# A change to a kernel

A Trainium2 kernel in raw Bass. Each change is traced through the code before it is run; then its result is given, and at the end why.

## The inputs

From the reference program:

~~~python
kernel_name = 'mk_flamingo_gated_d1_seqx_r2_573eb0'
~~~

The reference program's inputs, by name, type and shape:

~~~text
x: float32 [16, 512, 1024]
ctx_2048: float32 [16, 512, 1024]
g_xattn: float32 [1]
g_ffn: float32 [1]
L0_xattn_ssm_kernel: float32 [64, 1024]
L0_xattn_D: float32 [64]
L0_ffn_gate_w: float32 [1024, 7]
L0_ffn_expert_bias: float32 [7]
L0_ffn_shared_w1: float32 [1, 1024, 1024]
L0_ffn_shared_w2: float32 [1, 512, 1024]
L0_ffn_routed_w1: float32 [7, 1024, 1024]
L0_ffn_routed_w2: float32 [7, 512, 1024]
~~~

## The kernel

This version passes the check below. Parts that the changes do not touch are left out, as marked.

~~~python
import math
import numpy as np
import concourse.bass as bass
from concourse import mybir
from contextlib import ExitStack
F32 = mybir.dt.float32
F32R = mybir.dt.float32r
I32 = mybir.dt.int32
ALU = mybir.AluOpType
ACT = mybir.ActivationFunctionType
AX = mybir.AxisListType
P = 128
BANK = 512
HD = 8
PAIRS = HD * (HD + 1) // 2
EPS = 1e-5
LN = slice(0, 2)
# ... lines 18 to 25 left out
    def sem(self, name):
        return self.ctx.enter_context(self.nc.semaphore(f"{self.tag}_{name}"))
# ... lines 28 to 32 left out
def prepare_filters(nc, ssm_kernel, D, filt_hi, filt_lo, z_d, out):
    H, L = ssm_kernel.shape
# ... lines 35 to 62 left out
            nc.vector.tensor_tensor(full[:, P - 1:P], full[:, P - 1:P], d[:, :], ALU.add).then_inc(tapped, 1)
            dve.wait_ge(tapped, 1)
            nc.vector.tensor_copy(hi[:, :], full[:, :]).then_inc(rounded, 1)
            dve.wait_ge(rounded, 1)
            nc.vector.tensor_tensor(lo[:, :], full[:, :], hi[:, :].bitcast(F32), ALU.subtract).then_inc(split, 1)
def gated_conv(nc, x, xT, cT, g_xattn, gate_w, expert_bias, filt_hi, filt_lo, z_d, zT_d, logit_d, out):
    B, S, L = x.shape
    H = S // HD
    NT = L // P
    G = NT // 2
# ... lines 73 to 79 stand in the diff
    def toeplitz(filt):
        return bass.AP(filt.tensor, 0, [[PAD, H], [1, P], [1, L]])
    t_hi, t_lo = toeplitz(filt_hi), toeplitz(filt_lo)
    with ExitStack() as ctx:
        m = Pool(nc, ctx, "att")
        xn = m.sb("xn", [P, L])
        kT = m.sb("kT", [P, NT, B, HD])
        qT = [m.sb(f"qT{u}", [P, NT, B, HD]) for u in range(2)]
        kv = m.sb("kv", [P, G, B, PAIRS])
        kv_hi = [m.sb(f"kv_hi{u}", [P, NT, B, PAIRS], F32R) for u in range(2)]
        kv_lo = [m.sb(f"kv_lo{u}", [P, NT, B, PAIRS], F32R) for u in range(2)]
        tz_hi = [m.sb(f"tz_hi{u}", [P, L], F32R) for u in range(2)]
        tz_lo = [m.sb(f"tz_lo{u}", [P, L], F32R) for u in range(2)]
        y = [m.sb(f"y{u}", [P, NT, B, PAIRS]) for u in range(2)]
        prod = m.sb("prod", [P, G * B, HD, HD])
        oT = m.sb("oT", [P, NT, B * HD])
# ... lines 96 to 122 left out
        xn_in, kT_in = m.sem("xn_in"), m.sem("kT_in")
        xT_in = [m.sem(f"xT_in{u}") for u in range(2)]
        rT_in = [m.sem(f"rT_in{u}") for u in range(2)]
        tz_in = [m.sem(f"tz_in{u}") for u in range(2)]
        z_out, x1_out, l_out = m.sem("z_out"), m.sem("x1_out"), m.sem("l_out")
        zT_out = [m.sem(f"zT_out{u}") for u in range(2)]
        o_turned = m.sem("o_turned")
        y_done = m.sem("y_done")
        l_done = m.sem("l_done")
        spread_done = [m.sem(f"spread_done{k}") for k in range(2)]
        spread_set = [m.sem(f"spread_set{k}") for k in range(2)]
        y_set = m.sem("y_set")
        hi_set = m.sem("hi_set")
# ... lines 136 to 141 stand in the diff
        zT_set = m.sem("zT_set")
        lo_set = m.sem("lo_set")
        told = [m.sem(f"told{k}") for k in range(2)]
        multiplied = m.sem("multiplied")
        first_set = m.sem("first_set")
        summed = m.sem("summed")
        x1_set = m.sem("x1_set")
        x1T_set = m.sem("x1T_set")
        l_set = m.sem("l_set")
        ROOT = 3
        block = ctx.enter_context(nc.Block())
        def keys_of(half):
            return slice((1 - half) * G, (2 - half) * G)
        def wait(eng, sem, value):
            if not (isinstance(value, int) and value <= 0):
                eng.wait_ge(sem, value)
# ... lines 158 to 165 left out
            step(H - 1, 1, False, True, True, True)
        def uses(n, u):
            return 8 * (n - u) + 16
        @block.sync
        def _(sp):
            sp.dma_start(gw[:, :, :], gate_w.rearrange("(c p) e -> p c e", p=P)).then_inc(const, 16)
            sp.dma_start(bias[:, :], expert_bias.rearrange("(a e) -> a e", a=1).to_broadcast([P, E])).then_inc(const, 16)
            sp.dma_start(g[:, :], g_xattn.rearrange("(a e) -> a e", a=1).to_broadcast([P, 1])).then_inc(const, 16)
            def load_stats(h):
# ... lines 175 to 181 stand in the diff
                sp.dma_start(qT[u][:, :, :, :].rearrange("p t b i -> p t (b i)"), xT[h]).then_inc(xT_in[u], 16)
            def load_filter(h, u):
                wait(sp, y_done, NT * (h - 1))
                sp.dma_start(tz_hi[u][:, :].bitcast(F32), t_hi[h]).then_inc(tz_in[u], 16)
                sp.dma_start(tz_lo[u][:, :].bitcast(F32), t_lo[h]).then_inc(tz_in[u], 16)
            def load_residual_T(h, u):
                if not (isinstance(h, int) and h < 2):
                    sp.wait_ge(zT_out[u], uses(h - 2, u))
                    sp.sem_inc(passed, 1)
# ... lines 191 to 205 left out
            def step(h, u, ahead, back, back2, back3):
                if ahead:
                    load_filter(h + 1, 1 - u)
                load_queries(h, u)
                if ahead:
# ... lines 211 to 215 left out
                if not (isinstance(h, int) and h >= H - 2):
# ... lines 217 to 238 left out
        def _(pool):
# ... lines 240 to 244 left out
            def roots(k, h):
# ... lines 246 to 249 left out
                wait(pool, diag_set[k], 2 * h)
                if k == 1:
                    wait(pool, z_set, h)
                link(nc.gpsimd.tensor_tensor(root[k][:, 0:1], mv[k][:, 1:2], eps[:, :], ALU.add), 1)
                link(nc.gpsimd.tensor_tensor(root[k][:, 0:1], root[k][:, 0:1], minus_half[:, :], ALU.pow), 2)
                link(nc.gpsimd.tensor_tensor(root[k][:, 1:2], mv[k][:, 0:1], root[k][:, 0:1], ALU.mult), 3)
            def pairs(h, half):
                pool.wait_ge(kT_in, 16 * h + 16)
                wait(pool, lo_set, 2 * h + half)
# ... lines 259 to 267 stand in the diff
                for n, op in enumerate((ALU.mult, ALU.subtract)):
                    nc.gpsimd.tensor_tensor(t, t, spread[k][:, n:n + 1, :].to_broadcast([P, NT, P]), op).then_inc(done, 1)
                    pool.wait_ge(done, 2 * h + (n + 1))
            def queries(h, u):
                pool.wait_ge(xT_in[u], uses(h, u))
                normalise(qT[u][:, :, :, :].rearrange("p t b i -> p t (b i)"), 0, q_set, h)
            def first_terms(h, u, half):
                pool.wait_ge(y_set, NT * h + G * (half + 1))
# ... lines 276 to 284 stand in the diff
                normalise(zT[u][:, :, :], 1, zT_set, h)
            pairs(0, 0)
            pairs(0, 1)
            pairs(1, 0)
            def step(h, u, ahead, back, back2, back3):
                roots(0, h)
                if back:
                    first_terms(h - 1, 1 - u, 1)
                if ahead:
# ... lines 294 to 299 left out
                if not (isinstance(h, int) and h >= H - 2):
# ... lines 301 to 308 left out
        def _(act):
# ... lines 310 to 312 left out
            def spread_out(k, h):
                act.wait_ge(spread_done[k], h + 1)
                if k == 0:
                    wait(act, q_set, 2 * h)
                else:
                    wait(act, zT_set, 2 * h)
                nc.scalar.activation(spread[k][:, :, :], psB[:, k, :].rearrange("p (n r) -> p n r", n=2),
                                     ACT.Copy).then_inc(spread_set[k], 1)
            def diagonals(k, h):
                act.wait_ge(rooted[k], ROOT * h + ROOT)
                wait(act, spread_done[k], h)
                for n in range(2):
                    nc.scalar.activation(diag[k][:, n, :], ident[:, :], ACT.Identity,
                                         scale=root[k][:, n:n + 1]).then_inc(diag_set[k], 1)
            def normal(h):
                act.wait_ge(rooted[1], ROOT * h + 3)
                nc.scalar.activation(minus[:, :], root[1][:, 1:2], ACT.Copy, scale=-1.0).then_inc(minus_set, 1)
                act.wait_ge(minus_set, h + 1)
                wait(act, z_out, 16 * h)
                nc.scalar.activation(z[:, :], x1[:, :], ACT.Identity, bias=minus[:, 0:1],
                                     scale=root[1][:, 0:1]).then_inc(z_set, 1)
            def rows(h):
# ... lines 335 to 342 stand in the diff
            def conv_out(h, u, a):
                act.wait_ge(y_done, NT * h + a + 1)
                if a == 0:
                    wait(act, multiplied, 2 * (h - 1))
# ... lines 347 to 355 stand in the diff
                    high(h + 1, 1 - u, 0)
                conv_out(h, u, 2)
                if back2:
                    rows(h - 2)
# ... lines 360 to 365 stand in the diff
                    normal(h - 2)
                if ahead:
                    high(h + 1, 1 - u, 1)
                conv_out(h, u, 5)
                if back2:
                    spread_out(1, h - 2)
                for a in range(6, NT):
                    conv_out(h, u, a)
            steady(act, step)
# ... lines 375 to 383 left out
        def _(dve):
            def tell(k, h, src):
                wait(dve, rooted[k], ROOT * h)
                for c in range(2):
                    nc.vector.bn_stats(stats[k][:, c, :], src[:, c * (L // 2):(c + 1) * (L // 2)]).then_inc(told[k], 1)
# ... lines 389 to 394 left out
            def low(h, u, half):
                dve.wait_ge(hi_set, 2 * h + half + 1)
                nc.vector.tensor_tensor(kv_lo[u][:, keys_of(half)].rearrange("p t b i -> p (t b i)"),
                                        kv[:, :, :, :].rearrange("p t b i -> p (t b i)"),
                                        kv_hi[u][:, keys_of(half)].rearrange("p t b i -> p (t b i)").bitcast(F32),
                                        ALU.subtract).then_inc(lo_set, 1)
            def combine(h, u, half):
                dve.wait_ge(y_set, NT * h + G * (half + 1))
                dve.wait_ge(q_set, 2 * h + 2)
# ... lines 404 to 416 stand in the diff
                wait(dve, x1T_set, h)
                nc.vector.tensor_reduce(oT[:, half * G:(half + 1) * G, :].rearrange("p t (b j) -> p (t b) j", j=HD),
                                        prod[:, :, :, :], AX.X, ALU.add).then_inc(summed, 1)
            def residual(h, u):
                dve.wait_ge(summed, 2 * h + 2)
                dve.wait_ge(rT_in[u], uses(h, u))
                nc.vector.scalar_tensor_tensor(out=zT[u][:, :, :].rearrange("p t n -> p (t n)"),
                                               in0=oT[:, :, :].rearrange("p t n -> p (t n)"), scalar=tg[:, 0:1],
                                               in1=zT[u][:, :, :].rearrange("p t n -> p (t n)"),
                                               op0=ALU.mult, op1=ALU.add).then_inc(x1T_set, 1)
# ... lines 427 to 437 left out
            def step(h, u, ahead, back, back2, back3):
                if back:
                    combine(h - 1, 1 - u, 0)
                if ahead:
# ... lines 442 to 446 left out
                if ahead:
# ... lines 448 to 450 left out
                if ahead:
# ... lines 452 to 464 left out
        def _(pe):
            def conv(h, u, tiles):
                for a in tiles:
                    if a == 0:
                        pe.wait_ge(hi_set, 2 * h + 1)
                        pe.wait_ge(lo_set, 2 * h + 1)
                        pe.wait_ge(tz_in[u], 2 * uses(h, u))
                    if a == G:
                        pe.wait_ge(hi_set, 2 * h + 2)
                        pe.wait_ge(lo_set, 2 * h + 2)
                    wait(pe, y_set, NT * h + a - 1)
                    for c in range(a + 1):
                        for half in range(2):
                            acc = psY[a % 2][:, half, 0:NB * PAIRS]
                            d = (a - c) * P
                            hi = kv_hi[u][:, NT - 1 - c, half * NB:(half + 1) * NB, :].rearrange("p b i -> p (b i)")
                            lo = kv_lo[u][:, NT - 1 - c, half * NB:(half + 1) * NB, :].rearrange("p b i -> p (b i)")
                            nc.tensor.matmul(acc, tz_hi[u][:, d:d + P], hi, start=(c == 0), stop=False)
                            nc.tensor.matmul(acc, tz_hi[u][:, d:d + P], lo, start=False, stop=False)
                            last = nc.tensor.matmul(acc, tz_lo[u][:, d:d + P], hi, start=False, stop=(c == a))
                    last.then_inc(y_done, 1)
            def spread_in(k, h, other=0):
                pe.wait_ge(diag_set[k], 2 * h + 2)
                wait(pe, spread_set[k], h)
                wait(pe, spread_set[1 - k], h - 2 if k == 0 else other or h + 3)
                nc.tensor.matmul(psB[:, k, :], ones[:, :], diag[k][:, :, :].rearrange("p n r -> p (n r)"),
                                 start=True, stop=True).then_inc(spread_done[k], 1)
            def turn_x1(h, u):
                pe.wait_ge(x1T_set, h + 1)
                wait(pe, x1_set, h)
                for t in range(NT):
                    last = nc.tensor.transpose(psO[:, t * P:(t + 1) * P], zT[u][:, t, :], ident[:, :])
                last.then_inc(o_turned, 1)
            def logits(h, u):
                pe.wait_ge(zT_set, 2 * h + 2)
                wait(pe, l_set, h)
                for t in range(NT):
                    last = nc.tensor.matmul(psL[:, 0:E], zT[u][:, t, :], gw[:, t, :], start=(t == 0), stop=(t == NT - 1))
                last.then_inc(l_done, 1)
# ... lines 504 to 506 left out
            def step(h, u, ahead, back, back2, back3):
# ... lines 508 to 527 left out
def experts(nc, zT_d, z_d, logit_d, list_d, g_ffn, shared_w1, shared_w2, routed_w1, routed_w2, out,
            capacity, slots, H):
    D, F2 = shared_w1.shape[1:]
    F = F2 // 2
    E = routed_w1.shape[0]
    C, FC = D // P, F // P
    GE = 5
    M = slots // (2 * GE)
    TILES = E * 2 * GE
    GS = H // 2
    HALF = D // 2
    B = P // HD
    T = B * H * HD
    S = H * HD
# ... lines 542 to 545 left out
    assert slots == 2 * GE * M and M <= P and HALF <= BANK and GS % 2 == 0 and GS > GR + 4 and E % 2 == 1
    assert (BITS - FIRST) % 8 == 0 and E * H <= BANK
    o_rows = out[0:T, :].rearrange("(b h j) l -> h b j l", b=B, j=HD)
    with ExitStack() as ctx:
        m = Pool(nc, ctx, "moe")
        w1h = m.sb("w1h", [P, C, F2], F32R)
        w1l = m.sb("w1l", [P, C, F2], F32R)
        w2h = m.sb("w2h", [P, FC, D], F32R)
        w2l = m.sb("w2l", [P, FC, D], F32R)
        raw = m.sb("raw", [P, C * F2])
        raw1 = raw[:, :].rearrange("p (c f) -> p c f", c=C)
        raw2 = raw[:, 0:FC * D].rearrange("p (c n) -> p c n", c=FC)
        zin = [m.sb(f"zin{t}", [P, D]) for t in range(2)]
        zh = [m.sb(f"zh{u}", [P, C, 2 * P], F32R) for u in range(2)]
        zl = [m.sb(f"zl{u}", [P, C, 2 * P], F32R) for u in range(2)]
        act_s = [m.sb(f"act_s{j}", [P, 2 * P]) for j in range(2)]
        hid = [m.sb(f"hid{j}", [P, 2 * P]) for j in range(2)]
        hh = [m.sb(f"hh{u}", [P, FC, 2 * P], F32R) for u in range(2)]
        hl = [m.sb(f"hl{u}", [P, FC, 2 * P], F32R) for u in range(2)]
# ... lines 565 to 590 left out
        before = m.sb("before", [P, P])
# ... lines 592 to 594 left out
        def carve(area):
            at = [0]
            def piece(*shape):
                n = int(np.prod(shape))
                at[0] += n
                assert at[0] <= area.shape[1]
                flat = area[:, at[0] - n:at[0]]
                return flat if len(shape) == 1 else flat.rearrange("p (a b) -> p a b", a=shape[0])
# ... lines 603 to 608 left out
        late = carve(raw[:, FC * D:])
# ... lines 610 to 616 left out
        psR = psT[:, 1, 0:E * H]
        const = m.sem("const")
        made = m.sem("made")
        gate = m.sem("gate")
        passed = m.sem("passed")
        logit_in = m.sem("logit_in")
        numbered = m.sem("numbered")
        negexp = m.sem("negexp")
        counted = m.sem("counted")
        rdone = m.sem("rdone")
        tallied = m.sem("tallied")
        ranked = m.sem("ranked")
        routed = m.sem("routed")
        w1_in, w2_in = m.sem("w1_in"), m.sem("w2_in")
        w1h_set, w1l_set = m.sem("w1h_set"), m.sem("w1l_set")
        w2h_set, w2l_set = m.sem("w2h_set"), m.sem("w2l_set")
        z_in = [m.sem(f"z_in{t}") for t in range(2)]
        z_got = [m.sem(f"z_got{t}") for t in range(2)]
        z_turned = m.sem("z_turned")
        zh_set, zl_set = m.sem("zh_set"), m.sem("zl_set")
        up = m.sem("up")
        silu = m.sem("silu")
        gated = m.sem("gated")
        hh_set, hl_set = m.sem("hh_set"), m.sem("hl_set")
        down = m.sem("down")
        y_set = m.sem("y_set")
        res_in = [m.sem(f"res_in{t}") for t in range(2)]
# ... lines 644 to 655 left out
        def wait(eng, sem, value):
            if not (isinstance(value, int) and value <= 0):
                eng.wait_ge(sem, value)
        LAST = GS + E * GE
# ... lines 660 to 662 left out
        def schedule(eng, group, after_shared, after):
            group(0, 0, 0, 0, "shared", "shared")
            group(1, 1, 0, 1, "shared", "shared", [None, None, 0, 1])
            group(2, 0, 0, 2, "shared", "shared", [2, 3, 4, 5])
            with eng.Fori(1, SEARCH) as p:
                bit0 = (p - 1) * 8 + FIRST
                group(2 * p + 1, 1, 0, 3, "shared", "shared", [bit0 + j for j in range(4)])
                group(2 * p + 2, 0, 0, 4, "shared", "shared", [bit0 + (4 + j) for j in range(4)])
            group(GR, 1, 0, 3, "shared", "shared", ["compare", "scan ties", "scan ties on", "keep"])
            group(GR + 1, 0, 0, 4, "shared", "shared", ["scan kept", "scan kept on", "number", "first"])
            group(GR + 2, 1, 0, 3, "shared", "shared", ["second", "weigh", "no second", "no first"])
            group(GR + 3, 0, 0, 4, "shared", "shared")
            with eng.Fori(GR // 2 + 2, GS // 2 - 1) as p:
                group(2 * p + 1, 1, 0, 3, "shared", "shared")
                group(2 * p + 2, 0, 0, 4, "shared", "shared")
            group(GS - 1, 1, 0, GS - 1, "shared", "routed")
            after_shared()
            def expert(n, k0, u0, last):
                for i in range(GE):
                    group(k0 + i, (u0 + i) % 2, n, i, "routed", None if last and i == GE - 1 else "routed")
                after(n, k0 + GE - 1, (u0 + GE - 1) % 2, last)
            with eng.Fori(0, E // 2) as q:
# ... lines 685 to 690 stand in the diff
        def _(sp):
# ... lines 692 to 701 stand in the diff
                    wait(sp, zh_set, 2 * k + t - 1)
                    wait(sp, zl_set, 2 * k + t - 1)
                    sp.dma_start(zin[t][:, :], zT_d[2 * k + t].rearrange("p c n -> p (c n)")).then_inc(z_in[t], 16)
            def residual(k):
                for t in range(2):
                    wait(sp, stored[t], 16 * k)
                    sp.dma_start(y[t][:, :], o_rows[2 * k + t]).then_inc(res_in[t], 16)
            def store(k):
                for t in range(2):
                    sp.wait_ge(y_set, 4 * k + 2 * t + 2)
# ... lines 712 to 719 stand in the diff
            load_z(1)
            sp.wait_ge(rdone, SCORE_STEPS)
            residual(0)
            def shared_rows(k):
                load_z(k + 1)
                store(k - 1)
                residual(k)
            with sp.Fori(1, GR + 4) as k:
                shared_rows(k)
            sp.wait_ge(routed, 1)
            load_w1(1, routed_w1[0])
            with sp.Fori(GR + 4, GS - 1) as k:
                shared_rows(k)
            store(GS - 2)
            residual(GS - 1)
            store(GS - 1)
            for t in range(2):
                sp.wait_ge(stored[t], 16 * GS)
# ... lines 738 to 743 left out
        def _(pool):
            for number, pattern, base_, up_ in ((irow, [[0, P]], 0, 1), (icol, [[1, P]], 0, 0),
                                               (itok, [[HD, H]], 0, 1), (iexp, [[slots, E]], 0, 0)):
# ... lines 747 to 751 left out
            pool.wait_ge(routed, 1)
            def scatter_column(h):
                for n in range(2):
# ... lines 755 to 758 left out
                    wait(pool, scattered[1 - n], h * 16 + 16 * n)
# ... lines 760 to 769 left out
            def gather(k):
                r = k - GS
# ... lines 772 to 779 left out
            def scatter(k):
                r = k - GS
# ... lines 782 to 790 left out
            for k in range(GS, GS + 4):
                gather(k)
                if k == GS + 2:
                    for t in range(2):
                        pool.wait_ge(stored[t], 16 * GS)
                if k == GS + 3:
                    scatter(GS)
            with pool.Fori(GS + 1, LAST - 3) as k:
                gather(k + 3)
                scatter(k)
            for k in range(LAST - 3, LAST):
                scatter(k)
        @block.scalar
        def _(act):
            act.wait_ge(const, 16)
            nc.scalar.activation(tg[:, :], g[:, :], ACT.Tanh).then_inc(gate, 1)
            act.wait_ge(logit_in, 16)
# ... lines 808 to 816 stand in the diff
                    wait(act, down, 4 * k)
                nc.scalar.activation(w2h[:, c, :], raw2[:, c, :], ACT.Copy).then_inc(w2h_set, 1)
            def split(k, u, t, kind):
                w = width(kind)
                wait(act, up, FC * (k - 1))
                if kind == "shared":
                    act.wait_ge(z_in[t], 16 * (k + 1))
                    nc.scalar.activation(zh[u][:, :, t * w:(t + 1) * w],
                                         zin[t][:, :].rearrange("p (c n) -> p c n", c=C), ACT.Copy).then_inc(zh_set, 1)
                else:
                    act.wait_ge(z_turned, 2 * (k - GS) + (t + 1))
                    nc.scalar.activation(zh[u][:, :, t * w:(t + 1) * w].rearrange("p (b c) n -> p b c n", b=2),
                                         psT[:, :, 0:C // 2 * w].rearrange("p b (c n) -> p b c n", n=w),
                                         ACT.Copy).then_inc(zh_set, 1)
            def swish(k, j, w):
                act.wait_ge(up, FC * k + (j + 1))
                wait(act, gated, FC * k + (j - 1))
                nc.scalar.activation(act_s[j % 2][:, 0:2 * w], ps1[j % 2][:, 1, 0:2 * w], ACT.Silu).then_inc(silu, 1)
            def high(k, u, j, w):
                act.wait_ge(gated, FC * k + (j + 1))
                wait(act, down, 4 * (k - 1))
                nc.scalar.activation(hh[u][:, j, 0:2 * w], hid[j % 2][:, 0:2 * w], ACT.Copy).then_inc(hh_set, 1)
            def group(k, u, n, i, kind, next_kind, places=()):
                w = width(kind)
# ... lines 841 to 844 left out
                first = isinstance(i, int) and i == 0
# ... lines 846 to 856 left out
                    w2_high(n, 2, k)
                swish(k, 3, w)
                high(k, u, 3, w)
                if first:
                    w2_high(n, 3, k)
            def after_shared():
                act.wait_ge(up, FC * GS)
                w1_high(1)
            def after(n, k, u, last):
# ... lines 866 to 874 stand in the diff
            v = nc.vector
            done = [0]
            def link(ins):
                done[0] += 1
                ins.then_inc(rdone, 1)
                dve.wait_ge(rdone, done[0])
            def make_scores():
                dve.wait_ge(numbered, 4)
                v.memset(ones[:, :], 1.0)
# ... lines 884 to 889 left out
                v.tensor_scalar(spare[:, :], itok[:, 0:1].to_broadcast([P, H]), float(E * slots), None, ALU.add)
# ... lines 891 to 894 left out
                link(v.scalar_tensor_tensor(out=token[:, :], in0=rb[:, 0:H], scalar=float(S - HD),
                                            in1=token[:, :], op0=ALU.mult, op1=ALU.add))
# ... lines 897 to 899 left out
                link(v.tensor_tensor(under[:, :], under[:, :], same[:, :], ALU.mult))
# ... lines 901 to 904 left out
                for d in range(1, E):
                    lower, upper = slice(0, E - d), slice(d, E)
# ... lines 907 to 913 left out
                link(v.tensor_tensor(score[:, :, :], aff[:, :, :], rank, ALU.mult))
# ... lines 915 to 917 left out
            def find_bit(i):
# ... lines 919 to 922 left out
                step(v.tensor_tensor(cmp, score[:, :, :],
                                     cand[:, :].bitcast(F32).unsqueeze(2).to_broadcast([P, E, H]), ALU.is_ge), 2)
# ... lines 925 to 927 left out
                step(v.scalar_tensor_tensor(out=keep[:, :], in0=psC, scalar=float(capacity),
                                            in1=cand[:, :].bitcast(F32), op0=ALU.is_ge, op1=ALU.mult), 4)
# ... lines 930 to 937 left out
            def scan_ends(what):
                link(v.tensor_copy(scan[1], scan[0][:, :, H - 1:H].to_broadcast([P, E, H])))
                v.tensor_tensor(scan[0], scan[0], what, ALU.subtract).then_inc(counted, 1)
            def weigh(which, of, n):
                link(v.tensor_tensor(cmp, of, which.unsqueeze(1).to_broadcast([P, E, H]), ALU.is_equal))
                link(v.tensor_tensor(cmp, cmp, aff[:, :, :], ALU.mult))
                link(v.tensor_tensor(cmp, cmp, slot, ALU.mult))
                link(v.tensor_reduce(weight, cmp.rearrange("p e h -> p h e"), AX.X, ALU.add))
                link(v.tensor_copy(pay[:, :, n, 1].bitcast(F32), weight))
            def replace(which, n):
                link(v.tensor_tensor(gap, spare[:, :], which, ALU.subtract))
                link(v.tensor_tensor(gap, gap, none, ALU.mult))
# ... lines 950 to 955 left out
            def route(step):
                if step is None:
                    return
                if not isinstance(step, str):
                    find_bit(step)
                elif step == "compare":
                    done[0] = SCORE_STEPS + BIT_STEPS * BITS
                    limit = thr[:, :].bitcast(F32).unsqueeze(2).to_broadcast([P, E, H])
# ... lines 964 to 968 left out
                elif step == "scan ties on":
                    dve.wait_ge(tallied, BITS + 1)
                    link(v.tensor_scalar(room[:, :], psC, -1.0, float(capacity), ALU.mult, ALU.add))
                    scan_columns(ties, strides[split_at:])
                    scan_ends(ties)
                elif step == "keep":
                    dve.wait_ge(ranked, 1)
                    link(v.tensor_tensor(cmp, rows, room[:, :].unsqueeze(2).to_broadcast([P, E, H]), ALU.is_lt))
                    link(v.tensor_tensor(cmp, cmp, ties, ALU.mult))
# ... lines 978 to 983 left out
                elif step == "number":
                    dve.wait_ge(ranked, 2)
                    link(v.tensor_tensor(slot_a, rows, base[:, :].unsqueeze(2).to_broadcast([P, E, H]), ALU.add))
                    link(v.tensor_scalar(slot_b, slot_a, -BIG, None, ALU.add))
                    link(v.tensor_tensor(slot_b, slot_b, slot, ALU.mult))
# ... lines 989 to 992 left out
                elif step == "second":
                    link(v.tensor_scalar(slot_a, slot_a, 1.0, None, ALU.add))
                    link(v.tensor_tensor(slot_a, slot_a, slot, ALU.mult))
                    link(v.tensor_reduce(second, slot_a.rearrange("p e h -> p h e"), AX.X, ALU.max))
                elif step == "weigh":
                    weigh(second, slot_a, 1)
                    link(v.tensor_scalar(second, second, -1.0, None, ALU.add))
                elif step == "no second":
                    link(v.tensor_tensor(none, second, first, ALU.is_le))
                    replace(second, 1)
                elif step == "no first":
# ... lines 1004 to 1012 stand in the diff
                nc.vector.tensor_tensor(w2l[:, c, :], raw2[:, c, :], w2h[:, c, :].bitcast(F32),
                                        ALU.subtract).then_inc(w2l_set, 1)
            def split(k, u, t, kind):
                w = width(kind)
                dve.wait_ge(zh_set, 2 * k + (t + 1))
                if kind == "shared":
                    nc.vector.tensor_tensor(zl[u][:, :, t * w:(t + 1) * w],
                                            zin[t][:, :].rearrange("p (c n) -> p c n", c=C),
                                            zh[u][:, :, t * w:(t + 1) * w].bitcast(F32),
                                            ALU.subtract).then_inc(zl_set, 1)
                else:
                    nc.vector.tensor_tensor(zl[u][:, :, t * w:(t + 1) * w].rearrange("p (b c) n -> p b c n", b=2),
                                            psT[:, :, 0:C // 2 * w].rearrange("p b (c n) -> p b c n", n=w),
                                            zh[u][:, :, t * w:(t + 1) * w].rearrange("p (b c) n -> p b c n", b=2).bitcast(F32),
                                            ALU.subtract).then_inc(zl_set, 1)
            def gate_up(k, j, w):
                dve.wait_ge(silu, FC * k + (j + 1))
                wait(dve, hl_set, FC * k + (j - 1))
                nc.vector.tensor_tensor(hid[j % 2][:, 0:2 * w], ps1[j % 2][:, 0, 0:2 * w],
                                        act_s[j % 2][:, 0:2 * w], ALU.mult).then_inc(gated, 1)
            def low(k, u, j, w):
                dve.wait_ge(hh_set, FC * k + (j + 1))
                nc.vector.tensor_tensor(hl[u][:, j, 0:2 * w], hid[j % 2][:, 0:2 * w],
                                        hh[u][:, j, 0:2 * w].bitcast(F32), ALU.subtract).then_inc(hl_set, 1)
            def result(k, t, half, kind):
                dve.wait_ge(down, 4 * k + (2 * t + half + 1))
                cols = slice(half * HALF, (half + 1) * HALF)
                if kind == "shared":
                    dve.wait_ge(res_in[t], 16 * k + 16)
                    nc.vector.scalar_tensor_tensor(out=y[t][:, cols], in0=ps2[t][:, half, 0:HALF], scalar=tg[:, 0:1],
                                                   in1=y[t][:, cols], op0=ALU.mult, op1=ALU.add).then_inc(y_set, 1)
                else:
                    r = k - GS
# ... lines 1046 to 1056 stand in the diff
                first = isinstance(i, int) and i == 0
                for j in range(FC):
                    gate_up(k, j, w)
                    if next_kind and j % 2 == 0:
                        split(k + 1, 1 - u, j // 2, next_kind)
                    low(k, u, j, w)
                    if first:
                        w2_low(n, j)
                    if places:
# ... lines 1066 to 1086 stand in the diff
            def turn(k, t):
                pe.wait_ge(z_got[t], 16 * (k - GS) + 16)
                pe.wait_ge(zh_set, 2 * k + t)
                pe.wait_ge(zl_set, 2 * k + t)
                for c in range(C):
                    cc = c % (C // 2)
                    last = nc.tensor.transpose(psT[:, c // (C // 2), cc * M:(cc + 1) * M],
                                               zin[t][0:M, c * P:(c + 1) * P], ident[0:M, 0:M])
                last.then_inc(z_turned, 1)
            def first_product(k, u, j, w):
# ... lines 1097 to 1103 stand in the diff
                        last = nc.tensor.matmul(acc, w1l[:, c, cols], zh[u][:, c, 0:2 * w],
                                                start=False, stop=(c == C - 1))
                last.then_inc(up, 1)
            def second_product(k, u, w, place=None):
                pe.wait_ge(hh_set, FC * k + FC)
                pe.wait_ge(hl_set, FC * k + FC)
                for t in range(2):
                    rows = slice(t * w, (t + 1) * w)
                    for half in range(2):
                        wait(pe, y_set, 4 * k - 4 + (2 * t + half + 1))
                        acc = ps2[t][0:w, half, 0:HALF]
                        cols = slice(half * HALF, (half + 1) * HALF)
                        for f in range(FC):
                            nc.tensor.matmul(acc, hh[u][:, f, rows], w2h[:, f, cols], start=(f == 0), stop=False)
                            nc.tensor.matmul(acc, hh[u][:, f, rows], w2l[:, f, cols], start=False, stop=False)
                            last = nc.tensor.matmul(acc, hl[u][:, f, rows], w2h[:, f, cols],
                                                    start=False, stop=(f == FC - 1))
                        last.then_inc(down, 1)
# ... lines 1122 to 1125 left out
            def rank_tokens(what):
                def flat(a):
                    return a.rearrange("p e h -> p (e h)")
                nc.tensor.matmul(psR, under[:, :], flat(what), start=True, stop=False)
                nc.tensor.matmul(psR, same[:, :], flat(scan[0]), start=False, stop=False)
                nc.tensor.matmul(psR, before[:, :], flat(scan[1]), start=False, stop=True).then_inc(ranked, 1)
            def sum_partitions(step):
                if step is not None and not isinstance(step, str):
                    pe.wait_ge(counted, step + 1)
                    tally()
                elif step == "compare":
                    pe.wait_ge(counted, BITS + 1)
                    tally()
                elif step == "scan ties on":
                    pe.wait_ge(counted, BITS + 2)
                    rank_tokens(ties)
                elif step == "scan kept on":
                    pe.wait_ge(counted, BITS + 3)
                    rank_tokens(slot)
            def group(k, u, n, i, kind, next_kind, places=()):
# ... lines 1146 to 1157 stand in the diff
                    if next_kind == "routed" and j % 2 == 0:
                        turn(k + 1, j // 2)
                if not (isinstance(i, int) and i == 0):
                    if i == 1:
                        pe.wait_ge(w2h_set, FC * n + FC)
                        pe.wait_ge(w2l_set, FC * n + FC)
                    second_product(k - 1, 1 - u, w, places[FC - 1] if places else None)
            def after_shared():
                second_product(GS - 1, 1, P)
            def after(n, k, u, last):
# ... lines 1168 to 1170 left out
def build(nc, x, xT, cT, g_xattn, g_ffn, ssm_kernel, D, gate_w, expert_bias, shared_w1, shared_w2,
          routed_w1, routed_w2, out):
    B, S, L = x.shape
    H, T, E = S // HD, B * S, gate_w.shape[1]
# ... lines 1175 to 1189 left out
def head_tiles(a):
    B, S, L = a.shape
    return a.reshape(B, S // HD, HD, L // P, P).transpose(1, 4, 3, 0, 2).reshape(S // HD, P, L // P, B * HD)
def kernel(**inputs):
# ... lines 1194 to 1200 left out
    for name in _INS:
        a = np.ascontiguousarray(laid[name])
        arrays[f"in_{name}"] = a
        args.append(nc.dram_tensor(f"in_{name}", a.shape, mybir.dt.from_np(a.dtype), kind="ExternalInput").ap())
    B, S, L = laid["x"].shape
    out = nc.dram_tensor("out_0", (B * S + P, L), F32, kind="ExternalOutput").ap()
    build(nc, *args, out)
    r = run_bass_kernel_spmd(nc, [arrays], core_ids=[0])
    return np.ascontiguousarray(r.results[0]["out_0"][:B * S].reshape(B, S, L))
~~~

## The check

Each version is built for the chip and then run in the instruction-level simulator with its race detector on. The run must end, and the outputs must be finite and agree with the reference within bounds. A version can fail by a data race, a semaphore race, a deadlock, NaN or inf, wrong values, a read of memory that it has not written, or a refusal by the build. The simulator fills memory that was never written with NaN and refuses most reads of bytes that still belong to an earlier tile. The race detector takes semaphore waits and drains, with what follows from them, as order. Queue order serves between TensorE's matmuls and transposes, except in the row-tile case below; on another engine it does not order a compute instruction's write after an earlier compute instruction's read, whatever the distance. It also counts as data races, when nothing orders them, two engines on one PSUM bank and 32-partition quadrant, reads included; two matmuls from different row tiles of one tiling mode into one bank and quadrant; and two Pool instructions in which different Q7 cores both read or both write the same 16 partitions, the cores being counted from each operand's start partition. A wait on an engine's compute instruction covers its earlier compute instructions. Most reads of SBUF or PSUM bytes last written under another tensor's name are refused, padding included.

## Change 1, to the kernel above

~~~diff
--- before.py
+++ after.py
@@ -73,7 +73,7 @@
     E = gate_w.shape[1]
     NB = B // 2
     assert B * HD == P and H % 2 == 0 and H >= 6
-    off = [sum(HD - r for r in range(i)) for i in range(HD)]
+    off = [HD + sum(HD - 1 - r for r in range(i)) for i in range(HD)]
     x_rows = x.rearrange("b (h j) l -> h b j l", j=HD)
     z_rows = z_d[0:B * S, :].rearrange("(b h j) l -> h b j l", b=B, j=HD)
     o_rows = out[0:B * S, :].rearrange("(b h j) l -> h b j l", b=B, j=HD)
@@ -136,6 +136,7 @@
         z_set = m.sem("z_set")
         minus_set = m.sem("minus_set")
         kv_set = m.sem("kv_set")
+        sq_set = m.sem("sq_set")
         rooted = [m.sem(f"rooted{k}") for k in range(2)]
         diag_set = [m.sem(f"diag_set{k}") for k in range(2)]
         q_set = m.sem("q_set")
@@ -175,7 +176,7 @@
                 wait(sp, told[0], 3 * h - 1)
                 sp.dma_start(xn[:, :], x_rows[h]).then_inc(xn_in, 16)
             def load_keys(h):
-                wait(sp, kv_set, 2 * h)
+                wait(sp, hi_set, 2 * h)
                 sp.dma_start(kT[:, :, :, :].rearrange("p t b i -> p t (b i)"), cT[h]).then_inc(kT_in, 16)
             def load_queries(h, u):
                 wait(sp, summed, 2 * (h - 1))
@@ -259,9 +260,10 @@
                 wait(pool, hi_set, 2 * h + half)
                 ks = kT[:, keys_of(half)].rearrange("p t b i -> p (t b) i")
                 dst = kv[:, :, :, :].rearrange("p t b i -> p (t b) i")
-                for i in range(HD):
-                    last = nc.gpsimd.tensor_tensor(dst[:, :, off[i]:off[i] + HD - i], ks[:, :, i:HD],
-                                                   ks[:, :, i:i + 1].to_broadcast([P, G * B, HD - i]), ALU.mult)
+                for i in range(HD - 1):
+                    n = HD - 1 - i
+                    last = nc.gpsimd.tensor_tensor(dst[:, :, off[i]:off[i] + n], ks[:, :, i + 1:HD],
+                                                   ks[:, :, i:i + 1].to_broadcast([P, G * B, n]), ALU.mult)
                 last.then_inc(kv_set, 1)
             def normalise(t, k, done, h):
                 pool.wait_ge(spread_set[k], h + 1)
@@ -276,9 +278,10 @@
                 wait(pool, summed, 2 * h + half)
                 ys = y[u][:, half * G:(half + 1) * G].rearrange("p t b i -> p (t b) i")
                 qs = qT[u][:, half * G:(half + 1) * G].rearrange("p t b i -> p (t b) i")
-                nc.gpsimd.tensor_tensor(prod[:, :, 0:HD, 0], ys[:, :, 0:HD],
-                                        qs[:, :, 0:1].to_broadcast([P, G * B, HD]), ALU.mult)
-                nc.gpsimd.tensor_tensor(prod[:, :, 0, 1:HD], ys[:, :, 1:HD], qs[:, :, 1:HD],
+                n = HD - 1
+                nc.gpsimd.tensor_tensor(prod[:, :, 1:HD, 0], ys[:, :, off[0]:off[0] + n],
+                                        qs[:, :, 0:1].to_broadcast([P, G * B, n]), ALU.mult)
+                nc.gpsimd.tensor_tensor(prod[:, :, 0, 1:HD], ys[:, :, off[0]:off[0] + n], qs[:, :, 1:HD],
                                         ALU.mult).then_inc(first_set, 1)
             def z_turned(h, u):
                 pool.wait_ge(o_turned, h + 1)
@@ -335,8 +338,14 @@
                 act.wait_ge(o_turned, h + 1)
                 wait(act, x1_out, 16 * h)
                 nc.scalar.activation(x1[:, :], psO[:, :], ACT.Copy).then_inc(x1_set, 1)
+            def squares(h, half):
+                act.wait_ge(kT_in, 16 * h + 16)
+                wait(act, lo_set, 2 * h + half)
+                wait(act, hi_set, 2 * h + half)
+                nc.scalar.activation(kv[:, :, :, 0:HD], kT[:, keys_of(half)], ACT.Square).then_inc(sq_set, 1)
             def high(h, u, half):
                 act.wait_ge(kv_set, 2 * h + half + 1)
+                act.wait_ge(sq_set, 2 * h + half + 1)
                 wait(act, y_done, NT * (h - 1))
                 nc.scalar.activation(kv_hi[u][:, keys_of(half)].rearrange("p t b i -> p (t b i)"),
                                      kv[:, :, :, :].rearrange("p t b i -> p (t b i)"), ACT.Copy).then_inc(hi_set, 1)
@@ -347,9 +356,13 @@
                     wait(act, first_set, 2 * (h - 1))
                 nc.scalar.activation(y[u][:, a].rearrange("p (c b) i -> p c (b i)", c=2),
                                      psY[a % 2][:, :, 0:NB * PAIRS], ACT.Copy).then_inc(y_set, 1)
+            squares(0, 0)
             high(0, 0, 0)
+            squares(0, 1)
             high(0, 0, 1)
             def step(h, u, ahead, back, back2, back3):
+                if ahead:
+                    squares(h + 1, 0)
                 conv_out(h, u, 0)
                 conv_out(h, u, 1)
                 if ahead:
@@ -360,6 +373,8 @@
                 diagonals(0, h)
                 conv_out(h, u, 3)
                 spread_out(0, h)
+                if ahead:
+                    squares(h + 1, 1)
                 conv_out(h, u, 4)
                 if back2:
                     diagonals(1, h - 2)
@@ -404,13 +419,14 @@
                 wait(dve, summed, 2 * h + half)
                 ys = y[u][:, half * G:(half + 1) * G].rearrange("p t b i -> p (t b) i")
                 qs = qT[u][:, half * G:(half + 1) * G].rearrange("p t b i -> p (t b) i")
-                for i in range(1, HD):
-                    n = HD - i
-                    last = nc.vector.tensor_tensor(prod[:, :, i:HD, i], ys[:, :, off[i]:off[i] + n],
-                                                   qs[:, :, i:i + 1].to_broadcast([P, G * B, n]), ALU.mult)
-                    if n > 1:
-                        last = nc.vector.tensor_tensor(prod[:, :, i, i + 1:HD], ys[:, :, off[i] + 1:off[i] + n],
-                                                       qs[:, :, i + 1:HD], ALU.mult)
+                flat = prod[:, :, :, :].rearrange("p m j i -> p m (j i)")
+                nc.vector.tensor_tensor(flat[:, :, 0:HD * HD:HD + 1], ys[:, :, 0:HD], qs, ALU.mult)
+                for i in range(1, HD - 1):
+                    n = HD - 1 - i
+                    nc.vector.tensor_tensor(prod[:, :, i + 1:HD, i], ys[:, :, off[i]:off[i] + n],
+                                            qs[:, :, i:i + 1].to_broadcast([P, G * B, n]), ALU.mult)
+                    last = nc.vector.tensor_tensor(prod[:, :, i, i + 1:HD], ys[:, :, off[i]:off[i] + n],
+                                                   qs[:, :, i + 1:HD], ALU.mult)
                 last.then_inc(multiplied, 1)
                 dve.wait_ge(multiplied, 2 * h + half + 1)
                 dve.wait_ge(first_set, 2 * h + half + 1)
@@ -685,6 +701,8 @@
                 expert(2 * q + 1, 2 * GE * q + GS, 0, False)
                 expert(2 * q + 2, 2 * GE * q + (GS + GE), 1, False)
             expert(E, GS + GE * (E - 1), 0, True)
+        def block_cols(j, b):
+            return slice(b * F + j * P, b * F + (j + 1) * P)
         def width(kind):
             return P if kind == "shared" else M
         @block.sync
@@ -692,10 +710,13 @@
             def load_w1(n, src):
                 wait(sp, w2h_set, FC * n)
                 wait(sp, w2l_set, FC * n)
-                sp.dma_start(raw1, src.rearrange("(c p) f -> p c f", p=P)).then_inc(w1_in, 16)
+                for j in range(FC):
+                    for b in range(2):
+                        sp.dma_start(raw1[:, :, block_cols(j, b)],
+                                     src[:, block_cols(j, b)].rearrange("(c p) f -> p c f", p=P)).then_inc(w1_in, 16)
             def load_w2(n, src):
-                sp.wait_ge(w1h_set, C * (n + 1))
-                sp.wait_ge(w1l_set, C * (n + 1))
+                sp.wait_ge(w1h_set, 2 * FC * (n + 1))
+                sp.wait_ge(w1l_set, 2 * FC * (n + 1))
                 sp.dma_start(raw2, src.rearrange("(c p) n -> p c n", p=P)).then_inc(w2_in, 16)
             def load_z(k):
                 for t in range(2):
@@ -712,8 +733,8 @@
                     sp.dma_start(o_rows[2 * k + t], y[t][:, :]).then_inc(stored[t], 16)
             sp.dma_start(logit, logit_d).then_inc(logit_in, 16)
             sp.dma_start(g[:, :], g_ffn.rearrange("(a e) -> a e", a=1).to_broadcast([P, 1])).then_inc(const, 16)
+            load_z(0)
             load_w1(0, shared_w1[0])
-            load_z(0)
             sp.wait_ge(list_made, 2)
             sp.dma_start(list_d[0:E * slots, :].rearrange("(r q) c -> q r c", q=M), lists[:, :, :]).then_inc(list_init, 16)
             load_w2(0, shared_w2[0])
@@ -808,9 +829,11 @@
             nc.scalar.activation(aff[:, :, :], logit.rearrange("p h e -> p e h"), ACT.Exp,
                                  scale=-1.0).then_inc(negexp, 1)
             def w1_high(n):
-                act.wait_ge(w1_in, 16 * (n + 1))
-                for c in range(C):
-                    nc.scalar.activation(w1h[:, c, :], raw1[:, c, :], ACT.Copy).then_inc(w1h_set, 1)
+                for j in range(FC):
+                    act.wait_ge(w1_in, 32 * FC * n + 32 * (j + 1))
+                    for b in range(2):
+                        nc.scalar.activation(w1h[:, :, block_cols(j, b)], raw1[:, :, block_cols(j, b)],
+                                             ACT.Copy).then_inc(w1h_set, 1)
             def w2_high(n, c, k):
                 if c == 0:
                     act.wait_ge(w2_in, 16 * (n + 1))
@@ -866,9 +889,9 @@
                 if not last:
                     act.wait_ge(up, FC * (k + 1))
                     w1_high(n + 1)
-            w1_high(0)
             split(0, 0, 0, "shared")
             split(0, 0, 1, "shared")
+            w1_high(0)
             schedule(act, group, after_shared, after)
         @block.vector
         def _(dve):
@@ -1004,9 +1027,10 @@
                     link(v.tensor_scalar(none, first, BIG, None, ALU.is_equal))
                     replace(first, 0)
                     dve.sem_inc(routed, 1)
-            def w1_low(n, c):
-                dve.wait_ge(w1h_set, C * n + (c + 1))
-                nc.vector.tensor_tensor(w1l[:, c, :], raw1[:, c, :], w1h[:, c, :].bitcast(F32),
+            def w1_low(n, q):
+                dve.wait_ge(w1h_set, 2 * FC * n + (q + 1))
+                cols = block_cols(q // 2, q % 2)
+                nc.vector.tensor_tensor(w1l[:, :, cols], raw1[:, :, cols], w1h[:, :, cols].bitcast(F32),
                                         ALU.subtract).then_inc(w1l_set, 1)
             def w2_low(n, c):
                 dve.wait_ge(w2h_set, FC * n + (c + 1))
@@ -1046,11 +1070,11 @@
                     dve.wait_ge(y_free, 2 * r + (t + 1))
                     nc.vector.tensor_scalar(y[t][0:M, cols], ps2[t][0:M, half, 0:HALF],
                                             scale[:, bass.ds(2 * r + t, 1)], None, ALU.mult).then_inc(y_set, 1)
-            def results(k, kind, n, chunks):
-                per = -(-len(chunks) // 4)
+            def results(k, kind, n, blocks):
+                per = -(-len(blocks) // 4)
                 for q in range(4):
-                    for c in chunks[q * per:(q + 1) * per]:
-                        w1_low(n, c)
+                    for b in blocks[q * per:(q + 1) * per]:
+                        w1_low(n, b)
                     result(k, q // 2, q % 2, kind)
             def group(k, u, n, i, kind, next_kind, places=()):
                 w = width(kind)
@@ -1066,21 +1090,23 @@
                         route(places[j])
                 if not first:
                     turnover = next_kind == "routed" and (kind == "shared" or i == GE - 1)
-                    results(k - 1, kind, n + 1, list(range(C // 2)) if turnover else [])
+                    results(k - 1, kind, n + 1, list(range(FC)) if turnover else [])
             def after_shared():
-                results(GS - 1, "shared", 1, list(range(C // 2, C)))
+                results(GS - 1, "shared", 1, list(range(FC, 2 * FC)))
                 dve.wait_ge(list_in, 16)
                 nc.vector.tensor_scalar(scale[:, :], lists[:, :, 1].bitcast(F32), tg[0:M, 0:1], None,
                                         ALU.mult).then_inc(scaled, 1)
                 dve.wait_ge(scaled, 1)
             def after(n, k, u, last):
-                results(k, "routed", n + 1, [] if last else list(range(C // 2, C)))
+                results(k, "routed", n + 1, [] if last else list(range(FC, 2 * FC)))
             make_scores()
             dve.wait_ge(gate, 1)
-            for c in range(C):
-                w1_low(0, c)
+            w1_low(0, 0)
+            w1_low(0, 1)
             split(0, 0, 0, "shared")
             split(0, 0, 1, "shared")
+            for q in range(2, 2 * FC):
+                w1_low(0, q)
             schedule(dve, group, after_shared, after)
         @block.tensor
         def _(pe):
@@ -1097,7 +1123,7 @@
                 wait(pe, gated, FC * k + (j - 1))
                 for b in range(2):
                     acc = ps1[j % 2][:, b, 0:2 * w]
-                    cols = slice(b * F + j * P, b * F + (j + 1) * P)
+                    cols = block_cols(j, b)
                     for c in range(C):
                         nc.tensor.matmul(acc, w1h[:, c, cols], zh[u][:, c, 0:2 * w], start=(c == 0), stop=False)
                         nc.tensor.matmul(acc, w1h[:, c, cols], zl[u][:, c, 0:2 * w], start=False, stop=False)
@@ -1146,12 +1172,12 @@
                 w = width(kind)
                 if next_kind == "routed" and kind == "shared":
                     pe.wait_ge(routed, 1)
-                if isinstance(i, int) and i == 0:
-                    pe.wait_ge(w1h_set, C * n + C)
-                    pe.wait_ge(w1l_set, C * n + C)
                 pe.wait_ge(zh_set, 2 * k + 2)
                 pe.wait_ge(zl_set, 2 * k + 2)
                 for j in range(FC):
+                    if isinstance(i, int) and i == 0:
+                        pe.wait_ge(w1h_set, 2 * FC * n + 2 * (j + 1))
+                        pe.wait_ge(w1l_set, 2 * FC * n + 2 * (j + 1))
                     first_product(k, u, j, w)
                     if places and j > 0:
                         sum_partitions(places[j - 1])
~~~

### Trace

1. Hunks in order.
- `off`: diagonal products move to columns 0..7 of `kv` and `y`; off-diagonals follow.
- `sq_set`: new semaphore. `load_keys` now waits on `hi_set`.
- `pairs`: seven Pool products, i = 0..6, into `kv`.
- `first_terms`: writes `prod[:, :, 1:HD, 0]` and `prod[:, :, 0, 1:HD]`.
- `squares` on ScalarE writes `kv[..., 0:HD]`; `high` also waits for `sq_set`; four call sites.
- `combine`: diagonal of `prod` by a step of 9, then i = 1..6.
- `block_cols`; `load_w1` becomes 2*FC DMAs on `w1_in`; `load_w2` thresholds become 2*FC.
- `load_z(0)` moves before `load_w1(0)`; on ScalarE `split` moves before `w1_high(0)`.
- `w1_high`, `w1_low`, `results`, `after_shared`, `after` and the PE waits count column blocks instead of chunks of rows.

2. Indices. off[0]=8, off[1]=15, and off[6]=8+7+6+5+4+3+2=35 with n=1, so the last column is 35 and PAIRS is 36. Columns 0..7 come from `squares`, 8..35 from `pairs`. Every byte of `kv` is written, disjointly, before `high` reads it.

3. Do ScalarE and Pool overwrite `kv` too early? Both wait `lo_set` and `hi_set` at 2h+half, the number of earlier halves read by `low` and `high`. `high` waits `kv_set` and `sq_set` at 2h+half+1; `low` waits `hi_set` at 2h+half+1, which carries both writers. For h=0, half=1 the values are 1 and 1. The Pool products all start at partition 0, so each core keeps to its own rows. The `last` at i=6 covers the earlier ones. Closed by `wait(act, lo_set, 2 * h + half)` and `wait(act, hi_set, 2 * h + half)`, and the same pair on Pool.

4. Does the key load overwrite `kT` under a reader? `wait(sp, hi_set, 2 * h)` means both highs of h-1 are done, each after `kv_set` and `sq_set` of its half, so both readers of `kT` have finished. At h=1 the value is 2. `kT_in` gets one 16 per head, and the next is issued only after that wait, so both waiters see an unambiguous value.

5. Could the earlier squares deadlock? Prologue: squares(0,0), high(0,0), then squares(0,1) needs `lo_set` 1 from the VectorE `low`, which needs `hi_set` 1. That goes through. In step h, squares(h+1,0) needs `lo_set` 2h+2, work of the previous step. squares(h+1,1) needs low(h+1,0), which needs high(h+1,0), which the diff context shows earlier on ScalarE ("`high(h + 1, 1 - u, 0)`" before `conv_out(h, u, 2)`). VectorE's `combine(h - 1, 1 - u, 0)` ahead of it needs `y_set` only of head h-1. The exact places in lines 442-450 and 211-215 are left out; the printed lines show no cycle.

6. Is `prod` complete and right? `0:HD * HD:HD + 1` gives 0, 9, ..., 63: eight diagonal places, y(i,i)*q(i). Pool covers row 0 and column 0 without the corner. VectorE covers (j,i) and (i,j) for i=1..6, j>i; at i=6, n=1 that is (7,6) and (6,7). 8+14+42=64 places, none twice. The reduction waits for `multiplied` and `first_set`. Operands are SBUF tensors from partition 0. Nothing fails here.

7. Expert phase, the block counts. C, FC come from D and F; FC is at least 4 by `swish(k, 3, w)`. `w1_high` writes 2*FC blocks in the order (j,b); `w1_low` block q uses (q//2, q%2) and waits q+1. PE at j waits 2*FC*n+2(j+1): both halves of block j. `load_w2` waits for all 2*FC of both. The counts agree, and the turnover splits 0..FC-1 and FC..2FC-1.

8. Does the late use of `raw` (through `late = carve(raw[:, FC*D:])`) meet unfinished w1 reads? VectorE routing starts in group 1; by then group 0's `gate_up(0, FC-1)` has waited for `silu`, hence for `up` FC, hence for `w1l_set` 2*FC on PE. Ordered. Moving `load_z(0)` earlier needs no wait for k=0 on the printed lines; whether anything else is carved over `zin` lies in omitted lines.

9. Now `w1_in`. SP issues, with no wait between them:
`for j in range(FC): for b in range(2): sp.dma_start(raw1[:, :, block_cols(j, b)], ...).then_inc(w1_in, 16)`.
With FC=4 that is eight DMAs in flight, total 128. The consumer does `act.wait_ge(w1_in, 32 * FC * n + 32 * (j + 1))`: at n=0 the values are 32, 64, 96, 128. Does reaching 32 mean that DMAs (0,0) and (0,1) have landed?

10. The Trainium skill, in DMA: Bandwidth & Descriptors, says that completion is not FIFO per issuing engine, and that each of up to 16 DMA engines adds its own +1 when its share lands. With two DMAs in flight on one semaphore, a threshold for the earlier one can be met by increments of the later. Here 32 can be made of, say, 14 from (0,0), 14 from (0,1) and 4 from (1,0). Then `nc.scalar.activation(w1h[:, :, block_cols(0, 0)], raw1...)` reads `raw1` while part is still on its way. Only the last value, 128, is unambiguous.

11. Does another wait cover the gap? Between `load_w1(0, ...)` on SP and `w1_high(0)` on ScalarE there are only the `z_in` waits of `split`, for other DMAs. SP waits on nothing between the eight starts. The same holds at n=1, with thresholds 160, 192, 224, 256: earlier loads are complete there through `w2h_set`, but the eight new ones are again together. By contrast `tz_in` waits for the full pair with `2 * uses(h, u)`, and `z_in`, `res_in` and `stored` are split by t. The suspicion stands.

12. Is there an earlier fault? The attention phase closed in steps 2 to 6. VectorE's `w1_low` reads `raw1` after `w1h_set`, inheriting the same weak wait. The unordered read of `raw1` is the data-race side of the same fault, but the first thing a detector meets is the wait on `w1_in` that different increments can satisfy.

13. Weighing. The layout change, the new squares and the block counts hold on the printed lines. The partial waits on `w1_in`, with 2*FC DMAs outstanding, are ambiguous on every schedule. The forecast is a semaphore race at the first `w1_high(0)` wait, value 32. A pass would need same-queue DMA completions to be taken as ordered, which the DMA page denies.

Verdict before the run: it fails with a semaphore race (chance of passing: 18 in 100).

### Result

The version failed with a semaphore race.

~~~text
SemaphoreRace: Activation (I-4804) waits for semaphore $165 moe_w1_in >= 32, which can be met by SP (I-4209) (incremented it to 16), SP (I-4210) (incremented it to 32) and also by SP (I-4215) (incremented it to 112), SP (I-4216) (incremented it to 128): on hardware the wait may pass after either.
~~~

## Trying a fix

Step 10 found this fault: Activation's wait for moe_w1_in >= 32 counts I-4209 and I-4210, while I-4215 and I-4216, at 112 and 128, can also meet it. Each block pair `j` needs its own semaphore, whose full 32 per load makes the wait exact and keeps the loads split.

~~~diff
--- before.py
+++ after.py
@@ -644,5 +644,5 @@
         ranked = m.sem("ranked")
         routed = m.sem("routed")
-        w1_in, w2_in = m.sem("w1_in"), m.sem("w2_in")
+        w1_in, w2_in = [m.sem(f"w1_in{j}") for j in range(FC)], m.sem("w2_in")
         w1h_set, w1l_set = m.sem("w1h_set"), m.sem("w1l_set")
         w2h_set, w2l_set = m.sem("w2h_set"), m.sem("w2l_set")
@@ -714,5 +714,5 @@
                     for b in range(2):
                         sp.dma_start(raw1[:, :, block_cols(j, b)],
-                                     src[:, block_cols(j, b)].rearrange("(c p) f -> p c f", p=P)).then_inc(w1_in, 16)
+                                     src[:, block_cols(j, b)].rearrange("(c p) f -> p c f", p=P)).then_inc(w1_in[j], 16)
             def load_w2(n, src):
                 sp.wait_ge(w1h_set, 2 * FC * (n + 1))
@@ -831,5 +831,5 @@
             def w1_high(n):
                 for j in range(FC):
-                    act.wait_ge(w1_in, 32 * FC * n + 32 * (j + 1))
+                    act.wait_ge(w1_in[j], 32 * (n + 1))
                     for b in range(2):
                         nc.scalar.activation(w1h[:, :, block_cols(j, b)], raw1[:, :, block_cols(j, b)],
~~~

Each `w1_in[j]` gets 32 per load, and the wait asks for 32 * (n + 1), so it counts both DMAs of its pair and all earlier ones. The next load's increments follow `w2h_set`, which follows these waits through `w1h_set` and `load_w2`. With FC = 4 this adds three semaphores. What remains is a left-out use of `w1_in` or a fault that the first message hid, and both look unlikely. Chance of passing: 86 in 100.

The patched version passed the check.

The pass confirms that full totals per pair end the ambiguity and that no second fault which the check can see was hidden; the patched version was not run on a chip. The patch cures the fault and adds no order beyond what the data needs: ScalarE can still start on block pair 0 while later pairs load. It gives up three semaphores and no part of the change. The forecast left a left-out use of `w1_in` open, and the pass shows none that breaks.

## Why change 1 failed

The rule is on the Trainium skill's DMA page: DMAs of one issuing engine do not complete in order, and DMAs in flight on one semaphore can fill each other's count. Before the change one DMA brought the whole of `raw1`, and `16 * (n + 1)` needed all of it. By that page a chip would be harmed too: ScalarE could copy bytes that have not landed.

The trace in hindsight. Steps 9 and 10 decided it, and both hold.

Step 5 says "the diff context shows" `high(h + 1, 1 - u, 0)` before `conv_out(h, u, 2)`. That is false: the printed kernel shows it, and the diff does not.

Step 11 says there are "only the `z_in` waits of `split`" before `w1_high(0)`. ScalarE also waits for `const` at 16 and `logit_in` at 16, which belong to other DMAs too, so the finding holds.

The message's 128 confirms the FC of 4 that step 9 supposed. Steps 5 and 8 rested partly on left-out lines; the patched version keeps that code and passed the check.

To carry over. When one DMA is split into several on one semaphore so that its consumer can start early, check each wait below the total of all DMAs in flight: where nothing orders their increments, only the full total is unambiguous. Give each part that is waited for separately its own semaphore, or order the later parts' increments after that wait or after the increments that it counts.
